# State-space mixer layer followed by a gated MLP, both with residuals

A Trainium2 kernel in raw Bass, and a series of changes to it. Each change is traced through the code, then its result is given.

The mixer phase walks eight blocks of 128 tokens for two batches: PE projects normalised input in ten events per block, ScalarE evacuates them, and VectorE and GpSimd build the decay products that PE applies in eight head groups per batch. Decay rows travel through DRAM into a ring of four slots, which SP refills as `ring_free` counts finished groups. Weights are split into a high and a low part, ScalarE making the first and VectorE or GpSimd the second. The MLP phase handles four blocks of 512 tokens, each over eleven tiles of the inner width. Every engine has its own program, with the first and last block peeled from a `Fori`, and inside a phase counting semaphores are the only order between the engines.

## The inputs

The reference program's inputs, by name, type and shape:

~~~text
L0_attn_hidden_states: float32 [2, 1024, 512]
L0_attn_residual: float32 [2, 512, 512]
L0_attn_W_in: float32 [512, 2368]
L0_attn_conv_w: float32 [1280, 4]
L0_attn_conv_b: float32 [1280]
L0_attn_A_log: float32 [64]
L0_attn_D: float32 [64]
L0_attn_dt_bias: float32 [64]
L0_attn_norm_w: float32 [1024]
L0_attn_W_out: float32 [1024, 512]
L0_attn_mup_vector: float32 [2368]
L0_ffn_gate_w: float32 [1408, 512]
L0_ffn_up_w: float32 [1408, 512]
L0_ffn_down_w: float32 [512, 1408]
L0_ffn_gate_s: float32 [1408]
L0_ffn_up_s: float32 [1408]
L0_ffn_down_s: float32 [512]
~~~

## The kernel

This version passes the check below. Parts that the changes do not touch are left out, as marked.

~~~python
import concourse.bass as bass
from concourse import mybir
from contextlib import ExitStack
import numpy as np
F32 = mybir.dt.float32
F32R = mybir.dt.float32r
I32 = mybir.dt.int32
ACT = mybir.ActivationFunctionType
ALU = mybir.AluOpType
P = 128
BATCH, LEN, HID = 2, 1024, 512
D_SSM, STATE, HEADS, TAPS = 1024, 128, 64, 4
HEAD = D_SSM // HEADS
INTER = 1408
EPS = 1e-5
BLOCKS = LEN // P
TOK = BATCH * P
KT = HID // P
ZT = D_SSM // P
CT = ZT + 2
PT = ZT + CT + 1
COLS = PT * P
GROUPS = 8
GH = HEADS // GROUPS
POOL_TILES = 3
RING = 4
EVENTS = 10
PIECES = EVENTS + ZT // 2
DT_AT = 2 * D_SSM + 2 * STATE
AHEAD = 1
LOGN = 12
C_MUP, C_CW, C_CB, C_D, C_NW, C_DTB, C_ALOG = 0, PT, PT + 4 * CT, PT + 5 * CT, PT + 5 * CT + ZT, PT + 5 * CT + 2 * ZT, PT + 5 * CT + 2 * ZT + 1
C_N = C_ALOG + 1
MT = INTER // P
BT = 512
NB = BATCH * LEN // BT
TT = BT // P
RAW_SLOTS = 3
# ... lines 39 to 44 left out
def mixer_phase(nc, x, w_in, w_out, packed, decay_dram, x1_dram):
    with ExitStack() as ctx:
        def sb(name, shape, dt=F32):
            return ctx.enter_context(nc.sbuf_tensor(name, shape, dt))
        def sem(name):
            return ctx.enter_context(nc.semaphore(name))
# ... lines 51 to 74 left out
        neg_a = sb("neg_a", [P, 1])
        stats, moments = sb("stats", [P, BATCH, 6]), sb("moments", [P, BATCH, 2])
        spread, rstd = sb("spread", [P, BATCH]), sb("rstd", [P, BATCH])
        gvar, rs = sb("gvar", [P, BATCH]), sb("rs", [P, BATCH])
        minus_half, eps = sb("minus_half", [P, BATCH]), sb("eps", [P, BATCH])
        ones, zero = sb("ones", [P, 1]), sb("zero", [P, 1])
        last_row = sb("last_row", [P, P])
        def pb(name, banks=1):
            return ctx.enter_context(nc.psum_tensor(name, [P, 512 * banks], F32))
        ps_proj = [pb("ps_proj0"), pb("ps_proj1")]
        ps_tok, ps_out = pb("ps_tok"), pb("ps_out")
        ps_x, ps_y = pb("ps_x", 2), pb("ps_y", 2)
        ps_whole, ps_ss = ps_tok[:, 2 * P:3 * P], ps_tok[:, 3 * P:3 * P + 1]
# ... lines 88 to 117 left out
            sem("ss_made"), sem("gvar_made"), sem("gvar_eps"), sem("rs_made"), sem("out_made"), sem("x1_made"))
        x_by_block = x.rearrange("b (i p) h -> i p b h", p=P)
        x1_by_block = x1_dram.rearrange("b (i p) h -> i p b h", p=P)
        w_in_t = w_in.rearrange("(k p) n -> p k n", p=P)
        w_out_t = w_out.rearrange("(k p) n -> p k n", p=P)
        log_c = log1p_coefficients()
        def event_tiles(e):
            if e == 0:
                return [PT - 1]
            if e == 1:
                return [2 * ZT, 2 * ZT + 1]
            if e < 6:
                return [ZT + 2 * (e - 2), ZT + 2 * (e - 2) + 1]
# ... lines 131 to 137 left out
        LANDED_X, EARLY, LANDED_XRES = 6, EVENTS + 1, EVENTS + 2
# ... lines 139 to 145 left out
        CONV_RUNS = [[ZT, ZT + 1], list(range(POOL_TILES)), list(range(POOL_TILES, ZT))]
        CONV_ORDER = [m for run in CONV_RUNS for m in run]
        TAP_AT = {mk: n for n, mk in enumerate((m, k) for run in (0, 2) for k in range(1, TAPS) for m in CONV_RUNS[run])}
        N_TAPS = len(TAP_AT)
        eye1 = eye[:, 0, :]
        flat = "p g t -> p (g t)"
        SLOT_USES = GROUPS // RING
        POOL_MIXES = (GROUPS - 3, GROUPS - 1)
        POOL_BLOCK = sum(POOL_MIXES)
        DVE_BLOCK = BATCH * GROUPS - POOL_BLOCK
# ... lines 156 to 159 left out
        def _(sp):
# ... lines 161 to 174 left out
            def store_decay(j):
                sp.wait_ge(decay_cut, j + 1)
                sp.dma_start(decay_dram[bass.ds(j, 1), :, :, :].rearrange("a b h t -> (a b h) t"), decay[:]).then_inc(decay_out, 16)
            def load_decays(i, b, g, opening=False):
                if not opening:
                    sp.wait_ge(ring_free, GROUPS * (2 * i + b) + g - RING + 1)
                src = decay_dram[bass.ds(i, 1), b, g * GH:(g + 1) * GH, :].rearrange("a h t -> a (h t)")
                sp.dma_start(ring[:, g % RING, :, :].rearrange(flat),
                             src.to_broadcast([P, GH * P])).then_inc(ring_in[g % RING], 16)
            def load_res(i, b, first):
                if first:
                    sp.wait_ge(lo_made, LANDED_XRES)
                else:
                    sp.wait_ge(x1_out[b], 16 * i)
                sp.dma_start(xres[:, b, :], x_by_block[bass.ds(i, 1), :, b, :].rearrange("a p h -> (a p) h")).then_inc(xres_in[b], 16)
            def body(i, first, last):
                if not last:
                    sp.wait_ge(xn_turned, 2 * i + 2)
                    sp.dma_start(xin[:], x_by_block[bass.ds(i + 1, 1)].rearrange("a p b h -> (a p) b h")).then_inc(x_in, 16)
                for g in range(RING, GROUPS):
                    load_decays(i, 0, g)
                load_res(i, 0, first)
                for g in range(RING):
                    load_decays(i, 1, g)
                for g in range(RING, GROUPS):
                    load_decays(i, 1, g)
                load_res(i, 1, first)
                if not last:
                    store_decay(i + 1)
                    sp.wait_ge(decay_out, 16 * i + 32)
                    for g in range(RING):
                        load_decays(i + 1, 0, g)
            sp.wait_ge(lo_made, LANDED_X)
            store_decay(0)
            sp.wait_ge(decay_out, 16)
# ... lines 210 to 216 left out
        def _(pool):
            pool.memset(minus_half[:], -0.5).then_inc(zeroed, 1)
            pool.memset(eye[:], 0.0).then_inc(zeroed, 1)
            pool.memset(last_row[:], 0.0).then_inc(zeroed, 1)
            pool.memset(cin[:, :, :, 0:TAPS - 1], 0.0).then_inc(zeroed, 1)
            pool.memset(zero[:], 0.0).then_inc(zeroed, 1)
            pool.memset(ones[:], 1.0).then_inc(zeroed, 1)
            pool.memset(eps[:], EPS).then_inc(zeroed, 1)
            pool.wait_ge(zeroed, 7)
            pool.affine_select(out=eye[:], in_=eye[:], compare_op=ALU.not_equal, fill=1.0, base=0,
                               pattern=[[0, GH], [-1, P]], channel_multiplier=1).then_inc(filled, 1)
            def norm_scale(j):
                pool.wait_ge(moments_made, 2 * j + 2)
                pool.tensor_tensor(spread[:], moments[:, :, 1], eps[:], ALU.add).then_inc(eps_added, 1)
                pool.wait_ge(eps_added, j + 1)
                pool.tensor_tensor(rstd[:], spread[:], minus_half[:], ALU.pow).then_inc(rstd_made, 1)
            def add_taps(j, k):
                n = (TAPS - 1) * j + k - 1
                pool.wait_ge(tap_scaled, n + 1)
                pool.wait_ge(tap_added, n)
                if k == 1:
                    pool.wait_ge(tap_first, CT * j + 2 + POOL_TILES)
                sums = cx[:, 0:POOL_TILES, :, :].rearrange("p m b t -> p (m b t)")
                pool.tensor_tensor(sums, sums, tap[:].rearrange("p m b t -> p (m b t)"), ALU.add).then_inc(tap_added, 1)
            norm_scale(0)
            pool.affine_select(out=last_row[:], in_=last_row[:], compare_op=ALU.not_equal, fill=1.0, base=1 - P,
                               pattern=[[0, P]], channel_multiplier=1).then_inc(filled, 1)
            pool.wait_ge(a_made, 1)
            pool.tensor_scalar(neg_a[:], neg_a[:], -1.0, None, ALU.mult).then_inc(a_negated, 1)
            for k in range(1, TAPS):
                add_taps(0, k)
            pool.wait_ge(lo_made, EARLY)
            pool.memset(xpad[:], 0.0).then_inc(zeroed, 1)
            pool.memset(state[:], 0.0).then_inc(zeroed, 1)
            def mix(i, b, g):
                c = 2 * i + b
                slot = ring[:, g % RING, :, :]
                pool.wait_ge(end_kept, GROUPS * c + g + 1)
                pool.wait_ge(tok_kept, c + 1)
                pool.tensor_tensor(slot, slot, tok_cb[b].unsqueeze(1).to_broadcast([P, GH, P]),
                                   ALU.mult).then_inc(mixed_pool, 1)
            def fade_state(i, b):
                pool.wait_ge(whole_kept, i + 1)
                pool.wait_ge(carry_made, 2 * i + b + 1)
                s = state[:, b, :].rearrange("p (h d) -> p h d", h=HEADS)
                pool.tensor_tensor(s, s, whole[:, b, :].unsqueeze(2).to_broadcast([P, HEADS, HEAD]),
                                   ALU.mult).then_inc(state_faded, 1)
            def fold_squares(c):
                pool.wait_ge(squared, c + 1)
                half = ZT // 2
                pool.tensor_tensor(gated[:, 0:half, :], gated[:, 0:half, :], gated[:, half:, :], ALU.add).then_inc(sq_folded, 1)
            def rms_scale(c, b):
                pool.wait_ge(gvar_made, c + 1)
                pool.tensor_tensor(gvar[:, b:b + 1], gvar[:, b:b + 1], eps[:, 0:1], ALU.add).then_inc(gvar_eps, 1)
                pool.wait_ge(gvar_eps, c + 1)
                pool.tensor_tensor(rs[:, b:b + 1], gvar[:, b:b + 1], minus_half[:, 0:1], ALU.pow).then_inc(rs_made, 1)
            def body(i, first, last):
                for b in range(BATCH):
                    prev = 2 * i + b - 1
                    opening = first and b == 0
                    for g in range(RING):
                        mix(i, b, g)
                        if g == 1 and b == 0 and not last:
                            norm_scale(i + 1)
                    if not last:
                        fade_state(i, b)
                    if not opening:
                        fold_squares(prev)
                    for g in range(RING, GROUPS):
                        if g < POOL_MIXES[b]:
                            mix(i, b, g)
                        if b == 1 and g < RING + TAPS - 1 and not last:
                            add_taps(i + 1, g - RING + 1)
                        if g == (RING if b == 0 else RING + 2) and not opening:
                            rms_scale(prev, 1 - b)
            body(0, True, False)
            with pool.Fori(1, BLOCKS - 1) as i:
                body(i, False, False)
            body(BLOCKS - 1, False, True)
            fold_squares(2 * BLOCKS - 1)
            rms_scale(2 * BLOCKS - 1, 1)
        @block.scalar
        def _(act):
            act.wait_ge(consts_in, 16)
            act.activation(neg_a[:], col(C_ALOG), ACT.Exp).then_inc(a_made, 1)
            def weight_hi(n):
                act.wait_ge(raw_in[n], 32 if n == 0 else 16)
                hi, lo, raw = piece(n)
                if n < EVENTS:
                    act.activation(hi, raw, ACT.Copy).then_inc(hi_made, 1)
                    return
                for k in range(2):
                    made = act.activation(hi[:, k, :], raw[:, k, :], ACT.Copy, scale=col(C_NW + 2 * (n - EVENTS) + k))
                made.then_inc(hi_made, 1)
            def norm_hi(j, b):
                act.wait_ge(xn_turned, 2 * j + b + 1)
                act.activation(xn_hi[:, :, b * P:(b + 1) * P], ps_proj[b][:].rearrange("p (k t) -> p k t", k=KT),
                               ACT.Copy).then_inc(xn_hi_made, 1)
            def evacuate(j, e):
                act.wait_ge(projected, EVENTS * j + e + 1)
                if e == 0:
                    act.wait_ge(dt_made, j)
                    for made, part, f in ((dt_abs, dt_e, ACT.Abs), (evacuated, dt_v, ACT.Relu)):
                        for b in range(BATCH):
                            r = slice(b * HEADS, (b + 1) * HEADS)
                            last = act.activation(part[r, :], ps_proj[0][r, b * P:(b + 1) * P], f,
                                                  bias=consts[r, C_DTB:C_DTB + 1], scale=consts[r, C_MUP + PT - 1:C_MUP + PT])
                        last.then_inc(made, 1)
                    act.wait_ge(dt_abs, j + 1)
                    act.activation(dt_e[:], dt_e[:], ACT.Exp, scale=-1.0).then_inc(dt_exp, 1)
                    return
                if e == 1:
                    act.wait_ge(halo_kept, j)
                if e == 6:
                    act.wait_ge(gate_made, 2 * j)
                for half, m in enumerate(event_tiles(e)):
                    src = ps_proj[e % 2][:, half * TOK:(half + 1) * TOK].rearrange("p (b t) -> p b t", b=BATCH)
                    if m < ZT:
                        made = act.activation(sz[:, m, :, :], src, ACT.Silu, scale=col(C_MUP + m))
                    else:
                        made = act.activation(cin[:, m - ZT, :, TAPS - 1:], src, ACT.Copy, scale=col(C_MUP + m))
                made.then_inc(evacuated, 1)
            def make_decay(j):
                act.wait_ge(dt_made, j + 1)
                act.wait_ge(decay_out, 16 * j)
                act.activation(decay[:], dt_run[:, 0, :], ACT.Exp, scale=neg_a[:]).then_inc(decay_made, 1)
            def first_taps(j, run):
                for m in CONV_RUNS[run]:
# ... lines 345 to 367 left out
            def keep_halo(j):
                act.wait_ge(tap_made, N_TAPS * (j + 1))
                act.wait_ge(tap_scaled, (TAPS - 1) * (j + 1))
                act.activation(cin[:, :, :, 0:TAPS - 1], cin[:, :, :, P:], ACT.Copy).then_inc(halo_kept, 1)
            def keep_tok(i, b):
                act.wait_ge(tok_turned, 2 * i + b + 1)
                at, width = (0, 4 * P) if b == 0 else (4 * P, 2 * P)
                act.activation(tok[:, at:at + width], ps_tok[:, 0:width], ACT.Copy).then_inc(tok_kept, 1)
# ... lines 376 to 379 left out
            def make_skip(i, b):
                act.wait_ge(conv_made, CT * (i + 1))
                act.wait_ge(y_made, 2 * i + b)
                for m in range(ZT):
                    made = act.activation(skip[:, m, :], cx[:, m, b, :], ACT.Copy, scale=col(C_D + m))
                made.then_inc(skip_made, 1)
            def gate_hi(c):
                act.wait_ge(gate_made, c + 1)
                act.wait_ge(out_made, c)
                act.activation(g_hi[:], gated[:], ACT.Copy).then_inc(g_hi_made, 1)
            def square(c):
                act.wait_ge(g_split, c + 1)
                act.activation(gated[:], gated[:], ACT.Square).then_inc(squared, 1)
            def mean_square(c, b):
                act.wait_ge(ss_made, c + 1)
                act.wait_ge(rs_made, c)
                act.activation(gvar[:, b:b + 1], ps_ss, ACT.Copy, scale=1.0 / D_SSM).then_inc(gvar_made, 1)
            def store_x1(i, b, c):
                act.wait_ge(x1_made, c + 1)
                act.dma_start(x1_by_block[bass.ds(i, 1), :, b, :].rearrange("a p h -> (a p) h"),
                              xres[:, b, :]).then_inc(x1_out[b], 16)
            def body(i, first, last):
                c = 2 * i
                keep_tok(i, 0)
                if not first:
                    gate_hi(c - 1)
                evacuate(i, 6)
                if not first:
                    make_skip(i, 0)
                evacuate(i, 7)
                if not first:
                    square(c - 1)
                    store_x1(i - 1, 0, c - 2)
                keep_whole(i)
                if first:
                    for n in range(EARLY, PIECES):
                        weight_hi(n)
                evacuate(i, 8)
                evacuate(i, 9)
                if not last:
                    norm_hi(i + 1, 0)
                    norm_hi(i + 1, 1)
                if not first:
                    mean_square(c - 1, 1)
                else:
                    act.wait_ge(lo_made, PIECES)
                    make_skip(i, 0)
                if not last:
                    evacuate(i + 1, 0)
                keep_tok(i, 1)
                gate_hi(c)
                if not last:
                    evacuate(i + 1, 1)
                make_skip(i, 1)
                square(c)
                if not first:
                    store_x1(i - 1, 1, c - 1)
                if not last:
                    evacuate(i + 1, 2)
                    first_taps(i + 1, 0)
                    make_decay(i + 1)
                    evacuate(i + 1, 3)
                    first_taps(i + 1, 1)
                    scale_taps(i + 1, 1)
                    evacuate(i + 1, 4)
                    scale_taps(i + 1, 2)
                    evacuate(i + 1, 5)
                    first_taps(i + 1, 2)
                    scale_taps(i + 1, 3)
                mean_square(c, 0)
                if not last:
                    for run in range(3):
                        conv_silu(i + 1, run)
                    keep_halo(i + 1)
            for n in range(3):
                weight_hi(n)
            norm_hi(0, 0)
            norm_hi(0, 1)
            weight_hi(3)
            weight_hi(4)
            act.wait_ge(zeroed, 7)
            evacuate(0, 0)
            weight_hi(5)
            evacuate(0, 1)
            first_taps(0, 0)
            act.wait_ge(a_negated, 1)
            make_decay(0)
# ... lines 467 to 482 left out
            keep_halo(0)
            act.wait_ge(lo_made, EVENTS)
            body(0, True, False)
            with act.Fori(1, BLOCKS - 1) as i:
# ... lines 487 to 497 left out
        def _(dve):
            def weight_lo(n):
                dve.wait_ge(hi_made, n + 1)
                hi, lo, raw = piece(n)
                if n < EVENTS:
                    dve.tensor_tensor(lo, raw, hi, ALU.subtract).then_inc(lo_made, 1)
                    return
                for k in range(2):
                    made = dve.scalar_tensor_tensor(lo[:, k, :], raw[:, k, :], col(C_NW + 2 * (n - EVENTS) + k),
                                                    hi[:, k, :], ALU.mult, ALU.subtract)
                made.then_inc(lo_made, 1)
            def norm_stats(j):
                dve.wait_ge(x_in, 16 * j + 16)
# ... lines 511 to 516 left out
            def normalise(j):
                dve.wait_ge(rstd_made, j + 1)
                for b in range(BATCH):
                    dve.tensor_scalar(xin[:, b, :], xin[:, b, :], moments[:, b, 0:1], rstd[:, b:b + 1],
                                      ALU.subtract, ALU.mult).then_inc(xn_made, 1)
            def norm_lo(j, b):
                dve.wait_ge(xn_hi_made, 2 * j + b + 1)
                t = slice(b * P, (b + 1) * P)
                dve.tensor_tensor(xn_lo[:, :, t], ps_proj[b][:].rearrange("p (k t) -> p k t", k=KT), xn_hi[:, :, t],
                                  ALU.subtract).then_inc(xn_split, 1)
            def softplus(j, opening=False):
                dve.wait_ge(dt_exp, j + 1)
                dve.tensor_scalar(dt_p[:], dt_e[:], log_c[-1], None, ALU.mult).then_inc(soft_step, 1)
                for n, c in enumerate(reversed(log_c[:-1])):
                    dve.wait_ge(soft_step, LOGN * j + n + 1)
                    dve.scalar_tensor_tensor(dt_p[:], dt_p[:], c, dt_e[:], ALU.add, ALU.mult).then_inc(soft_step, 1)
                dve.wait_ge(soft_step, LOGN * (j + 1))
                if not opening:
                    dve.wait_ge(tok_turned, 2 * j - 1)
                dve.tensor_tensor(dt_run[:, 0, :], dt_v[:], dt_p[:], ALU.add).then_inc(dt_made, 1)
            def run_decay(j):
                dve.wait_ge(decay_made, j + 1)
                dve.tensor_tensor_scan(dt_run[:, 1, :], decay[:], zero[:].to_broadcast([P, P]), 1.0,
                                       ALU.mult, ALU.add).then_inc(run_made, 1)
                dve.wait_ge(run_made, j + 1)
                dve.memset(decay[:, 0:1], 0.0).then_inc(decay_cut, 1)
            def conv_taps(j, run):
                for k in range(1, TAPS):
                    for m in CONV_RUNS[run]:
                        if k == 1:
                            dve.wait_ge(tap_first, CT * j + CONV_ORDER.index(m) + 1)
                        else:
                            dve.wait_ge(tap_made, N_TAPS * j + TAP_AT[m, k - 1] + 1)
                        dve.scalar_tensor_tensor(cx[:, m, :, :], cin[:, m, :, k:k + P], col(C_CW + 4 * m + k),
                                                 cx[:, m, :, :], ALU.mult, ALU.add).then_inc(tap_made, 1)
            by_pair = xpad[:].rearrange("p (q o) d -> p q (o d)", o=2)
            PAIR = HEADS // 2
# ... lines 554 to 561 left out
            def make_xpad(i, b):
                c = 2 * i + b
                dve.wait_ge(x_turned, c + 1)
                dve.wait_ge(tok_kept, c + 1)
                dve.wait_ge(ring_free, GROUPS * c)
                for odd in range(2):
                    dve.tensor_tensor(xpad_half(odd), by_head_half(ps_x[:], odd), pick(tok_dt[b], odd),
                                      ALU.mult).then_inc(xpad_made, 1)
            def scale_carry(i, b):
                dve.wait_ge(carry_made, 2 * i + b + 1)
                v = "p (h d) -> p h d"
                run = tok_run[b].unsqueeze(2).to_broadcast([P, HEADS, HEAD])
                dve.tensor_tensor(rows[:].rearrange(v, d=HEAD), ps_x[:].rearrange(v, d=HEAD), run,
                                  ALU.mult).then_inc(carry_scaled, 1)
            def scan(i, b, g):
                dve.wait_ge(ring_in[g % RING], 16 * (SLOT_USES * (2 * i + b) + g // RING + 1))
                slot = ring[:, g % RING, :, :].rearrange(flat)
                dve.tensor_tensor_scan(slot, slot, eye[:].rearrange(flat), 0.0, ALU.mult, ALU.add).then_inc(scanned, 1)
            def keep_end(i, b, g):
                dve.wait_ge(scanned, GROUPS * (2 * i + b) + g + 1)
                dve.tensor_copy(to_end[:, g * GH:(g + 1) * GH], ring[:, g % RING, :, P - 1]).then_inc(end_kept, 1)
            def mix(i, b, g):
                c = 2 * i + b
                slot = ring[:, g % RING, :, :]
                dve.wait_ge(end_kept, GROUPS * c + g + 1)
                dve.tensor_tensor(slot, slot, tok_cb[b].unsqueeze(1).to_broadcast([P, GH, P]),
                                  ALU.mult).then_inc(mixed, 1)
            def make_xw(i, b):
                c = 2 * i + b
                dve.wait_ge(end_kept, GROUPS * (c + 1))
                dve.wait_ge(carry_added, c + 1)
                for odd in range(2):
                    dve.tensor_tensor(by_head_half(rows[:], odd), xpad_half(odd), pick(to_end[:], odd),
                                      ALU.mult).then_inc(xw_made, 1)
            def update_state(c, b):
                dve.wait_ge(update_made, c + 1)
                dve.wait_ge(state_faded, c + 1)
                dve.tensor_tensor(state[:, b, :], state[:, b, :], ps_x[:], ALU.add).then_inc(state_made, 1)
            def make_y(c):
                dve.wait_ge(ring_free, GROUPS * (c + 1))
                dve.wait_ge(skip_made, c + 1)
                dve.wait_ge(ss_made, c)
                dve.tensor_tensor(gated[:].rearrange("p m t -> p (m t)"), skip[:].rearrange("p m t -> p (m t)"), ps_y[:],
                                  ALU.add).then_inc(y_made, 1)
            def gate(i, b, c):
                dve.wait_ge(y_made, c + 1)
                dve.wait_ge(evacuated, EVENTS * i + EVENTS)
                dve.tensor_tensor(gated[:], gated[:], sz[:, :, b, :], ALU.mult).then_inc(gate_made, 1)
            def gate_lo(c):
                dve.wait_ge(g_hi_made, c + 1)
                dve.tensor_tensor(g_lo[:], gated[:], g_hi[:], ALU.subtract).then_inc(g_split, 1)
            def make_x1(i, b, c):
                dve.wait_ge(out_made, c + 1)
                dve.wait_ge(rs_made, c + 1)
                dve.wait_ge(xres_in[b], 16 * i + 16)
                dve.scalar_tensor_tensor(xres[:, b, :], ps_out[:], rs[:, b:b + 1], xres[:, b, :],
                                         ALU.mult, ALU.add).then_inc(x1_made, 1)
            def scan_keep(i, b, g):
                scan(i, b, g)
                keep_end(i, b, g)
            def turn_over(i, b, first, last):
                opening = first and b == 0
                prev = 2 * i + b - 1
                scan_keep(i, b, 0)
                if not opening:
                    make_y(prev)
                    if not (last and b == 1):
                        update_state(prev, 1 - b)
                    gate(i if b else i - 1, 1 - b, prev)
                make_xpad(i, b)
                scan_keep(i, b, 1)
                scale_carry(i, b)
                if b == 0 and not last:
                    norm_stats(i + 1)
                if not first:
                    make_x1(i - 1, b, prev - 1)
                if not opening:
                    gate_lo(prev)
                scan_keep(i, b, 2)
                scan_keep(i, b, 3)
            def body(i, first, last):
                turn_over(i, 0, first, last)
                if not last:
                    normalise(i + 1)
                scan_keep(i, 0, 4)
                scan_keep(i, 0, 5)
                if first:
                    for n in range(EARLY, PIECES):
                        weight_lo(n)
                scan_keep(i, 0, 6)
                scan_keep(i, 0, 7)
                if not last:
                    norm_lo(i + 1, 0)
                    norm_lo(i + 1, 1)
                for g in range(POOL_MIXES[0], GROUPS):
                    mix(i, 0, g)
                make_xw(i, 0)
                turn_over(i, 1, first, last)
                if not last:
                    softplus(i + 1)
                scan_keep(i, 1, 4)
                if not last:
                    conv_taps(i + 1, 0)
                    run_decay(i + 1)
                for g in range(5, GROUPS):
                    scan_keep(i, 1, g)
                if not last:
                    conv_taps(i + 1, 2)
                for g in range(POOL_MIXES[1], GROUPS):
                    mix(i, 1, g)
                if not last:
                    make_xw(i, 1)
# ... lines 674 to 676 left out
            weight_lo(1)
            weight_lo(2)
            norm_lo(0, 0)
            norm_lo(0, 1)
            weight_lo(3)
            weight_lo(4)
            softplus(0, opening=True)
            weight_lo(5)
            conv_taps(0, 0)
            dve.wait_ge(filled, 2)
            run_decay(0)
            for n in range(6, EARLY):
                weight_lo(n)
            conv_taps(0, 2)
            dve.wait_ge(zeroed, 9)
            body(0, True, False)
            with dve.Fori(1, BLOCKS - 1) as i:
                body(i, False, False)
            body(BLOCKS - 1, False, True)
            c = 2 * BLOCKS - 1
            make_y(c)
# ... lines 698 to 702 left out
        def _(pe):
            def turn_xn(j, b, opening=False):
                pe.wait_ge(xn_made, 2 * j + b + 1)
                if not opening:
# ... lines 707 to 709 left out
                made.then_inc(xn_turned, 1)
            def project(j, e, halves=(0, 1)):
                tiles = event_tiles(e)
                for half in halves[:len(tiles)]:
# ... lines 714 to 724 left out
                    if m == tiles[-1]:
                        made.then_inc(projected, 1)
            def turn_tok(i, b, opening=False):
                pe.wait_ge(conv_made, CT * i + 2)
                pe.wait_ge(tok_kept, 2 * i + b)
# ... lines 730 to 736 left out
                else:
                    pe.wait_ge(whole_kept, i + 1)
                pe.matmul(ps_tok[:, P:2 * P], cx[:, ZT, b, :], cx[:, ZT + 1, b, :], start=True, stop=True).then_inc(tok_turned, 1)
            def turn_x(i, b, updated):
                pe.wait_ge(conv_made, CT * (i + 1))
# ... lines 742 to 765 left out
            def group(i, b, g):
                c = 2 * i + b
                if g < POOL_MIXES[b]:
                    pe.wait_ge(mixed_pool, POOL_BLOCK * i + b * POOL_MIXES[0] + g + 1)
                else:
                    pe.wait_ge(mixed, DVE_BLOCK * i + b * (GROUPS - POOL_MIXES[0]) + g - POOL_MIXES[b] + 1)
                for q in range(2):
                    for pair in range(GH // 2):
                        h = 2 * pair + q
                        made = pe.matmul(ps_y[32 * pair:32 * pair + 32, g * P:(g + 1) * P], xpad[:, g * GH + h, :],
                                         ring[:, g % RING, h, :], start=False, stop=(q == 1), skip_group_check=True)
                made.then_inc(ring_free, 1)
            def update(c, b):
                pe.wait_ge(xw_made, 2 * c + 2)
                for h in range(2):
                    made = pe.matmul(ps_x[:, h * 512:(h + 1) * 512], tok_b[b], rows[:, h * 512:(h + 1) * 512],
                                     start=True, stop=True)
                made.then_inc(update_made, 1)
            def project_out(c):
                pe.wait_ge(g_split, c + 1)
                pe.wait_ge(x1_made, c)
                if isinstance(c, int) and c == 0:
                    pe.wait_ge(lo_made, PIECES)
                for k in range(ZT):
                    pe.matmul(ps_out[:], g_hi[:, k, :], wout_hi[:, k, :], start=(k == 0), stop=False)
                    pe.matmul(ps_out[:], g_hi[:, k, :], wout_lo[:, k, :], start=False, stop=False)
                    made = pe.matmul(ps_out[:], g_lo[:, k, :], wout_hi[:, k, :], start=False, stop=(k == ZT - 1))
                made.then_inc(out_made, 1)
            def sum_squares(c, i, kept):
                pe.wait_ge(sq_folded, c + 1)
                pe.wait_ge(tok_kept, kept)
                pe.wait_ge(whole_kept, i + 1)
                for m in range(ZT // 2):
                    made = pe.matmul(ps_ss, gated[:, m, :], ones[:], start=(m == 0), stop=(m == ZT // 2 - 1))
                made.then_inc(ss_made, 1)
            def body(i, first, last):
# ... lines 802 to 817 left out
                project(i, 9)
                group(i, 0, 3)
                if not last:
                    turn_xn(i + 1, 0)
                    turn_xn(i + 1, 1)
                if not first:
                    project_out(c - 1)
                    sum_squares(c - 1, i, c + 1)
                group(i, 0, 4)
                group(i, 0, 5)
                if not last:
                    project(i + 1, 0)
                group(i, 0, 6)
                group(i, 0, 7)
                turn_tok(i, 1)
                if not last:
                    update(c, 0)
                    project(i + 1, 1, [0])
# ... lines 836 to 862 left out
            for e in range(6):
                pe.wait_ge(lo_made, e + 1)
                project(0, e)
            pe.wait_ge(filled, 2)
            pe.wait_ge(lo_made, EVENTS)
            body(0, True, False)
            with pe.Fori(1, BLOCKS - 1) as i:
# ... lines 870 to 874 left out
def mlp_phase(nc, x1_dram, gate_w, up_w, down_w, packed, down_s, out):
    with ExitStack() as ctx:
        def sb(name, shape, dt=F32):
            return ctx.enter_context(nc.sbuf_tensor(name, shape, dt))
        def sem(name):
            return ctx.enter_context(nc.semaphore(name))
# ... lines 881 to 897 left out
        pb = [ctx.enter_context(nc.psum_tensor(f"pb{n}", [P, BT], F32)) for n in range(8)]
# ... lines 899 to 931 left out
        def _(sp):
# ... lines 933 to 937 left out
            sp.dma_start(scales[:], packed).then_inc(scales_in, 16)
            sp.dma_start(scale_d[:], down_s.to_broadcast([P, HID])).then_inc(scales_in, 16)
            for n, (kind, m) in enumerate(pieces):
                if n == 2 * ahead:
                    sp.wait_ge(turned, TT)
                    load_x(1)
                if n >= RAW_SLOTS:
                    sp.wait_ge(lo_made, n - RAW_SLOTS + 1)
                src = down_t[:, m, :] if kind == "down" else (gate_t if kind == "gate" else up_t)[:, :, m * P:(m + 1) * P]
                sp.dma_start(piece(n, 0)[1], src).then_inc(raw_in[n % RAW_SLOTS], 16)
            def body(j, first, last):
                for t in range(TT):
                    if t == 1 and not (first or last):
                        sp.wait_ge(turned, TT * j + TT)
                        load_x(j + 1)
                    sp.wait_ge(stored[t % 2], AHEAD + 16 * (2 * j + t // 2))
                    sp.dma_start(res[:, t % 2, :], x_by_block[bass.ds(j, 1), :, t, :].rearrange("a p h -> (a p) h")).then_inc(res_in[t % 2], 16)
                    if t >= 1:
                        store(j, t - 1)
                store(j, TT - 1)
# ... lines 958 to 966 left out
            for n in range(2):
                sp.wait_ge(stored[n], AHEAD + 16 * 2 * NB)
        @block.gpsimd
        def _(pool):
            pool.sem_inc(out_ready, AHEAD)
            pool.memset(minus_half[:], -0.5).then_inc(zeroed, 1)
            pool.memset(eps[:], EPS).then_inc(zeroed, 1)
            pool.memset(eye[:], 0.0).then_inc(zeroed, 1)
            pool.wait_ge(zeroed, 3)
            pool.affine_select(out=eye[:], in_=eye[:], compare_op=ALU.not_equal, fill=1.0, base=0,
                               pattern=[[-1, P]], channel_multiplier=1).then_inc(filled, 1)
            def norm_scale(j):
                pool.wait_ge(moments_made, TT * j + TT)
                pool.tensor_tensor(spread[:], moments[:, :, 1], eps[:], ALU.add).then_inc(eps_added, 1)
                pool.wait_ge(eps_added, j + 1)
                pool.tensor_tensor(rstd[:], spread[:], minus_half[:], ALU.pow).then_inc(rstd_made, 1)
            def body(j, first, last):
                if not (first or last):
                    norm_scale(j + 1)
                for t in range(TT):
                    pool.wait_ge(down_scaled, AHEAD + TT * j + t + 1)
                    pool.wait_ge(res_in[t % 2], 16 * (2 * j + t // 2 + 1))
                    pool.tensor_tensor(res[:, t % 2, :], res[:, t % 2, :], hidden[:, t % 2, :], ALU.add).then_inc(out_ready, 1)
            norm_scale(0)
            for n in range(PIECES2):
                if n == with_tile[3][0]:
                    norm_scale(1)
                pool.wait_ge(hi_made, n + 1)
                lo, r = piece(n, 1)
                pool.tensor_tensor(lo, r, piece(n, 0)[0], ALU.subtract).then_inc(lo_made, 1)
            body(0, True, False)
            with pool.Fori(1, NB - 1) as j:
                body(j, False, False)
            body(NB - 1, False, True)
        @block.scalar
        def _(act):
            def weight_hi(n):
                act.wait_ge(raw_in[n % RAW_SLOTS], 16 * (n // RAW_SLOTS + 1))
                hi, r = piece(n, 0)
                act.activation(hi, r, ACT.Copy).then_inc(hi_made, 1)
            def norm_hi(j, t):
                act.wait_ge(turned, TT * j + t + 1)
                act.activation(xn_hi[:, :, t_cols(t)], ps_t[t % 2][:].rearrange("p (k t) -> p k t", k=KT), ACT.Copy).then_inc(xhi_made, 1)
            def body(j, first, last):
                for m in range(MT):
                    n = MT * j + m
                    if first:
                        for w in with_tile[m]:
                            weight_hi(w)
                    act.wait_ge(gu_made, n + 1)
                    if m >= 2:
                        act.wait_ge(hidden_made, AHEAD + n - 1)
                    else:
                        act.wait_ge(hidden_made, AHEAD + MT * j)
                    act.activation(silu_g[:, m % 2, :], ps_g[m % 2][:], ACT.Silu, scale=scales[:, m:m + 1]).then_inc(silu_made, 1)
                    act.wait_ge(hidden_made, AHEAD + n + 1)
                    act.activation(h_hi[:, m, :], hidden[:, m % 2, :], ACT.Copy).then_inc(hhi_made, 1)
                if not last:
                    for t in range(TT):
                        norm_hi(j + 1, t)
# ... lines 1027 to 1050 left out
            def norm_lo(j, t):
                dve.wait_ge(xhi_made, TT * j + t + 1)
                dve.tensor_tensor(xn_lo[:, :, t_cols(t)], ps_t[t % 2][:].rearrange("p (k t) -> p k t", k=KT),
                                  xn_hi[:, :, t_cols(t)], ALU.subtract).then_inc(split, 1)
# ... lines 1055 to 1064 left out
            def body(j, first, last):
                for m in range(MT):
                    n = MT * j + m
                    if first:
                        for w in with_tile[m]:
                            lo_part_max(w)
                        if m == MT - 2:
                            dve.wait_ge(max_made, PIECES2)
                            dve.tensor_reduce(lo_max[:, PIECES2:], lo_max[:, 0:PIECES2], mybir.AxisListType.X,
                                              ALU.max, apply_absolute_value=True).then_inc(max_made, 1)
                    dve.wait_ge(silu_made, n + 1)
                    if m >= 2:
                        dve.wait_ge(h_split, n - 1)
                    else:
                        dve.wait_ge(out_ready, AHEAD + TT * j)
                    dve.scalar_tensor_tensor(hidden[:, m % 2, :], ps_u[m % 2][:], scales[:, MT + m:MT + m + 1],
                                             silu_g[:, m % 2, :], ALU.mult, ALU.mult).then_inc(hidden_made, 1)
                    dve.wait_ge(hhi_made, n + 1)
                    dve.tensor_tensor(h_lo[:, m, :], hidden[:, m % 2, :], h_hi[:, m, :], ALU.subtract).then_inc(h_split, 1)
                    if first and m == MT - 1:
                        dve.wait_ge(row_in, 16)
                        dve.tensor_reduce(lo_any[:], lo_row[:], mybir.AxisListType.X, ALU.max, apply_absolute_value=True).then_inc(any_made, 1)
                    if m == 2 and not last:
                        norm(j + 1)
                    if m == 5 and not last:
                        normalise(j + 1)
                dve.wait_ge(h_split, MT * j + MT)
                scale_down(j, 0)
                scale_down(j, 1)
                if not last:
                    for t in range(TT):
                        norm_lo(j + 1, t)
                scale_down(j, 2)
                scale_down(j, 3)
# ... lines 1099 to 1178 left out
def kernel(**inputs):
# ... lines 1180 to 1182 left out
    A, M = "L0_attn_", "L0_ffn_"
# ... lines 1184 to 1201 left out
    d = {name: nc.dram_tensor(name, v.shape, mybir.dt.from_np(v.dtype), kind="ExternalInput").ap() for name, v in arrays.items()}
    out = nc.dram_tensor("out", (BATCH, LEN, HID), F32, kind="ExternalOutput").ap()
    decay_dram = nc.dram_tensor("decay_dram", (BLOCKS, BATCH, HEADS, P), F32, kind="Internal").ap()
    x1_dram = nc.dram_tensor("x1_dram", (BATCH, LEN, HID), F32, kind="Internal").ap()
# ... lines 1206 to 1210 left out
~~~

## The check

Each version is built for the chip and then run in the instruction-level simulator with its race detector on. The run must end, and the outputs must be finite and agree with the reference within bounds. A version can fail by a data race (a PSUM bank conflict among them), a semaphore race, a deadlock, NaN or inf, wrong values, a read of memory that it has not written, or a refusal by the build. The simulator fills memory that was never written with NaN and refuses most reads of bytes that still belong to an earlier tile.

## Change 1, to the kernel above

~~~diff
--- before.py
+++ after.py
@@ -419,14 +419,15 @@
                 if not last:
                     norm_hi(i + 1, 0)
                     norm_hi(i + 1, 1)
+                    evacuate(i + 1, 0)
                 if not first:
                     mean_square(c - 1, 1)
                 else:
                     act.wait_ge(lo_made, PIECES)
                     make_skip(i, 0)
-                if not last:
-                    evacuate(i + 1, 0)
                 keep_tok(i, 1)
+                if not last:
+                    make_decay(i + 1)
                 gate_hi(c)
                 if not last:
                     evacuate(i + 1, 1)
@@ -437,7 +438,6 @@
                 if not last:
                     evacuate(i + 1, 2)
                     first_taps(i + 1, 0)
-                    make_decay(i + 1)
                     evacuate(i + 1, 3)
                     first_taps(i + 1, 1)
                     scale_taps(i + 1, 1)
@@ -643,26 +643,25 @@
                 turn_over(i, 0, first, last)
                 if not last:
                     normalise(i + 1)
-                scan_keep(i, 0, 4)
-                scan_keep(i, 0, 5)
-                if first:
-                    for n in range(EARLY, PIECES):
-                        weight_lo(n)
-                scan_keep(i, 0, 6)
-                scan_keep(i, 0, 7)
-                if not last:
-                    norm_lo(i + 1, 0)
-                    norm_lo(i + 1, 1)
-                for g in range(POOL_MIXES[0], GROUPS):
-                    mix(i, 0, g)
+                for g in range(RING, GROUPS):
+                    scan_keep(i, 0, g)
+                    if g >= POOL_MIXES[0]:
+                        mix(i, 0, g)
+                    if g == GROUPS - 2 and first:
+                        for n in range(EARLY, PIECES):
+                            weight_lo(n)
+                    if g == GROUPS - 2 and not last:
+                        norm_lo(i + 1, 0)
+                        norm_lo(i + 1, 1)
                 make_xw(i, 0)
+                if not last:
+                    softplus(i + 1)
                 turn_over(i, 1, first, last)
                 if not last:
-                    softplus(i + 1)
+                    run_decay(i + 1)
                 scan_keep(i, 1, 4)
                 if not last:
                     conv_taps(i + 1, 0)
-                    run_decay(i + 1)
                 for g in range(5, GROUPS):
                     scan_keep(i, 1, g)
                 if not last:
@@ -781,12 +780,13 @@
                     made = pe.matmul(ps_x[:, h * 512:(h + 1) * 512], tok_b[b], rows[:, h * 512:(h + 1) * 512],
                                      start=True, stop=True)
                 made.then_inc(update_made, 1)
-            def project_out(c):
-                pe.wait_ge(g_split, c + 1)
-                pe.wait_ge(x1_made, c)
-                if isinstance(c, int) and c == 0:
-                    pe.wait_ge(lo_made, PIECES)
-                for k in range(ZT):
+            def project_out(c, tiles=range(ZT)):
+                if tiles[0] == 0:
+                    pe.wait_ge(g_split, c + 1)
+                    pe.wait_ge(x1_made, c)
+                    if isinstance(c, int) and c == 0:
+                        pe.wait_ge(lo_made, PIECES)
+                for k in tiles:
                     pe.matmul(ps_out[:], g_hi[:, k, :], wout_hi[:, k, :], start=(k == 0), stop=False)
                     pe.matmul(ps_out[:], g_hi[:, k, :], wout_lo[:, k, :], start=False, stop=False)
                     made = pe.matmul(ps_out[:], g_lo[:, k, :], wout_hi[:, k, :], start=False, stop=(k == ZT - 1))
~~~

ScalarE's evacuate(i + 1, 0) and make_decay(i + 1) and VectorE's softplus(i + 1) and run_decay(i + 1) move earlier, VectorE's mixes interleave with its scans, and project_out gains a tiles argument. Two things are to be checked: whether PE can reach project(i + 1, 0) without work ScalarE now places after evacuate(i + 1, 0), and whether dt_run is overwritten only after block i's readers finish.

PE runs `project_out`, `sum_squares`, groups 4 and 5, then `project(i + 1, 0)`. From ScalarE these use `gate_hi(c - 1)`, `square(c - 1)`, `keep_tok(i, 0)`, `keep_whole(i)` and both `norm_hi` calls, all in front of the moved evacuation. Group 4 needs GpSimd's mix 4, which precedes `rms_scale`, the consumer of the later `mean_square(c - 1, 1)`. Group 5 needs `mixed` at 4i + 1, from VectorE's mix 5, now ahead of `norm_lo`. `make_skip(0, 0)` serves `make_y(0)` in `turn_over(0, 1)`. PE needs nothing behind the evacuation.

`softplus(i + 1)` waits for `tok_turned` at 2(i + 1) - 1 = 2i + 1, the increment of `turn_tok(i, 0)`. `keep_tok` copies four blocks for b = 0 and two for b = 1; the extra two match the two planes of `dt_run`, whose 128 rows hold both batches. The other reader, `make_decay(i)`, was awaited by `run_decay(i)` through `decay_made`. `run_decay(i + 1)` stands further down VectorE's queue, and its `make_decay(i + 1)` asks only for `dt_made` and the finished store of the old decay. Both planes are overwritten after their readers.

Verdict: it passes the check.

Result: the version passed the check.

## Change 2, to the kernel above

~~~diff
--- before.py
+++ after.py
@@ -980,8 +980,8 @@
                 pool.tensor_tensor(spread[:], moments[:, :, 1], eps[:], ALU.add).then_inc(eps_added, 1)
                 pool.wait_ge(eps_added, j + 1)
                 pool.tensor_tensor(rstd[:], spread[:], minus_half[:], ALU.pow).then_inc(rstd_made, 1)
-            def body(j, first, last):
-                if not (first or last):
+            def body(j, last):
+                if not last:
                     norm_scale(j + 1)
                 for t in range(TT):
                     pool.wait_ge(down_scaled, AHEAD + TT * j + t + 1)
@@ -989,15 +989,12 @@
                     pool.tensor_tensor(res[:, t % 2, :], res[:, t % 2, :], hidden[:, t % 2, :], ALU.add).then_inc(out_ready, 1)
             norm_scale(0)
             for n in range(PIECES2):
-                if n == with_tile[3][0]:
-                    norm_scale(1)
                 pool.wait_ge(hi_made, n + 1)
                 lo, r = piece(n, 1)
                 pool.tensor_tensor(lo, r, piece(n, 0)[0], ALU.subtract).then_inc(lo_made, 1)
-            body(0, True, False)
-            with pool.Fori(1, NB - 1) as j:
-                body(j, False, False)
-            body(NB - 1, False, True)
+            with pool.Fori(0, NB - 1) as j:
+                body(j, False)
+            body(NB - 1, True)
         @block.scalar
         def _(act):
             def weight_hi(n):
~~~

In the MLP phase, GpSimd's norm_scale(1) moves from the weight-piece loop to the start of body(0), and blocks 0 to NB - 2 become one Fori. Two things are to be checked: whether VectorE's normalise(1) can get its rstd_made without weight pieces that depend on VectorE passing it, and whether norm_scale runs once per block with the moments_made and eps_added counts it waits for.

VectorE's tile loop in `body(0)` calls `normalise(j + 1)` at m = 5, which needs the second `rstd_made`. Only `norm_scale(1)` gives it, and GpSimd now reaches that call after `for n in range(PIECES2)`, each trip of which waits for `hi_made` at n + 1. ScalarE makes those pieces at the top of each tile, `for w in with_tile[m]`, spread over the tiles; VectorE first asks for all `PIECES2` at tile MT - 2 = 9.

VectorE stops at m = 5 with tiles 0 to 5 of `hidden` written, so `hidden_made` stands at AHEAD + 6 = 7. ScalarE goes on to tile 6 and stops at `act.wait_ge(hidden_made, AHEAD + n + 1)`, which asks for 8. The pieces of the later tiles never get their high part, GpSimd stays in the weight loop on `hi_made`, `norm_scale(1)` is never issued, and VectorE never leaves `normalise(1)`.

The counts themselves fit: `norm_scale(0)` and three trips, j = 0 to 2, make four calls for NB = 4, with `eps_added` at 1 to 4 and `moments_made` at 4 to 16. The order alone closes the circle.

Verdict: it deadlocks.

Result: the version deadlocked.

~~~text
DeadlockException: Deadlock detected!
simulate(): machine quiescent with 59 timeline(s) still parked — deadlock:
  core 0 I-3830: parked on SemWait { wait: SyncWait { sync_type: semaphore, id: 190, ant_name: Some("wlo_made"), wait_mode: sem_ge_imm, wait_value: Some(26), wait_reg: None }, receive_overhead_ns: 0 }
  core 0 I-4009: parked on SemWait { wait: SyncWait { sync_type: semaphore, id: 189, ant_name: Some("whi_made"), wait_mode: sem_ge_imm, wait_value: Some(26), wait_reg: None }, receive_overhead_ns: 35 }
  core 0 I-4011: parked on DeviceAcquire { device: Engine { engine: Pool, component: WAIT_STAGE }, role: OTHER, parts: DeviceParts { mask: 65535, mode: 0 } }
  core 0 I-4013: parked on DeviceAcquire { device: Engine { engine: Pool, component: WAIT_STAGE }, role: OTHER, parts: DeviceParts { mask: 65535, mode: 0 } }
[cut]
~~~

## Change 3, on top of change 1

~~~diff
--- before.py
+++ after.py
@@ -790,7 +790,8 @@
                     pe.matmul(ps_out[:], g_hi[:, k, :], wout_hi[:, k, :], start=(k == 0), stop=False)
                     pe.matmul(ps_out[:], g_hi[:, k, :], wout_lo[:, k, :], start=False, stop=False)
                     made = pe.matmul(ps_out[:], g_lo[:, k, :], wout_hi[:, k, :], start=False, stop=(k == ZT - 1))
-                made.then_inc(out_made, 1)
+                if tiles[-1] == ZT - 1:
+                    made.then_inc(out_made, 1)
             def sum_squares(c, i, kept):
                 pe.wait_ge(sq_folded, c + 1)
                 pe.wait_ge(tok_kept, kept)
@@ -821,12 +822,14 @@
                     turn_xn(i + 1, 0)
                     turn_xn(i + 1, 1)
                 if not first:
-                    project_out(c - 1)
+                    project_out(c - 1, range(ZT // 2))
+                if not last:
+                    project(i + 1, 0)
+                if not first:
+                    project_out(c - 1, range(ZT // 2, ZT))
                     sum_squares(c - 1, i, c + 1)
                 group(i, 0, 4)
                 group(i, 0, 5)
-                if not last:
-                    project(i + 1, 0)
                 group(i, 0, 6)
                 group(i, 0, 7)
                 turn_tok(i, 1)
~~~

PE's project_out(c - 1) is split into two halves with project(i + 1, 0) between them, ahead of group(i, 0, 4), and out_made is incremented only after the last tile. Two things are to be checked: whether the partial sum in ps_out survives project(i + 1, 0), and whether everything project(i + 1, 0) waits for can arrive before group(i, 0, 4) and group(i, 0, 5) run.

`ps_out` is 512 fp32 wide, a whole 2 KiB bank, and `evacuate(i + 1, 0)` takes its event from `ps_proj[0]`, another bank. The PSUM page of the Trainium skill says that a starting matmul clears written-bits only in the bank it writes. In `ps_out` only k = 0 has `start`, in the first half; k = 4 to 7 add to bits still set. `out_made` comes once, with tile 7, and the skill's TensorE page has matmuls complete in program order. `gate_hi(c)` waits for `out_made` at c, so `g_hi` stays whole between the halves. The partial sum survives.

The projection's input comes from `norm_lo(i + 1, 0)` and `norm_lo(i + 1, 1)`, which VectorE issues after scans 4, 5, 6 and mixes 5, 6. Loads for those scans wait for `ring_free` at 16i + 1, 2 and 3, that is groups 0 to 2. The mixes wait for VectorE's own `end_kept`. `xn_hi_made` comes from `norm_hi`, fed by the `turn_xn` calls just ahead on PE, and in the first block `weight_hi` precedes both. None of this uses group 4 or 5, so the projection can run ahead of them.

Verdict: it passes the check.

Result: the version passed the check.

## Change 4, on top of change 3

~~~diff
--- before.py
+++ after.py
@@ -78,6 +78,7 @@
         gvar, rs = sb("gvar", [P, BATCH]), sb("rs", [P, BATCH])
         minus_half, eps = sb("minus_half", [P, BATCH]), sb("eps", [P, BATCH])
         ones, zero = sb("ones", [P, 1]), sb("zero", [P, 1])
+        log_terms = sb("log_terms", [P, LOGN])
         last_row = sb("last_row", [P, P])
         def pb(name, banks=1):
             return ctx.enter_context(nc.psum_tensor(name, [P, 512 * banks], F32))
@@ -121,6 +122,8 @@
         w_in_t = w_in.rearrange("(k p) n -> p k n", p=P)
         w_out_t = w_out.rearrange("(k p) n -> p k n", p=P)
         log_c = log1p_coefficients()
+        ZEROED = 7 + LOGN
+        SOFT_STEPS = 2 * LOGN - 1
         def event_tiles(e):
             if e == 0:
                 return [PT - 1]
@@ -222,7 +225,9 @@
             pool.memset(zero[:], 0.0).then_inc(zeroed, 1)
             pool.memset(ones[:], 1.0).then_inc(zeroed, 1)
             pool.memset(eps[:], EPS).then_inc(zeroed, 1)
-            pool.wait_ge(zeroed, 7)
+            for n, c in enumerate(log_c):
+                pool.memset(log_terms[:, n:n + 1], c).then_inc(zeroed, 1)
+            pool.wait_ge(zeroed, ZEROED)
             pool.affine_select(out=eye[:], in_=eye[:], compare_op=ALU.not_equal, fill=1.0, base=0,
                                pattern=[[0, GH], [-1, P]], channel_multiplier=1).then_inc(filled, 1)
             def norm_scale(j):
@@ -230,6 +235,22 @@
                 pool.tensor_tensor(spread[:], moments[:, :, 1], eps[:], ALU.add).then_inc(eps_added, 1)
                 pool.wait_ge(eps_added, j + 1)
                 pool.tensor_tensor(rstd[:], spread[:], minus_half[:], ALU.pow).then_inc(rstd_made, 1)
+            def softplus(j, opening=False):
+                def term(n):
+                    return log_terms[:, n:n + 1].to_broadcast([P, P])
+                pool.wait_ge(dt_exp, j + 1)
+                pool.tensor_tensor(dt_p[:], dt_e[:], term(LOGN - 1), ALU.mult).then_inc(soft_step, 1)
+                done = 1
+                for n in reversed(range(LOGN - 1)):
+                    pool.wait_ge(soft_step, SOFT_STEPS * j + done)
+                    pool.tensor_tensor(dt_p[:], dt_p[:], term(n), ALU.add).then_inc(soft_step, 1)
+                    pool.wait_ge(soft_step, SOFT_STEPS * j + done + 1)
+                    pool.tensor_tensor(dt_p[:], dt_p[:], dt_e[:], ALU.mult).then_inc(soft_step, 1)
+                    done += 2
+                pool.wait_ge(soft_step, SOFT_STEPS * (j + 1))
+                if not opening:
+                    pool.wait_ge(tok_turned, 2 * j - 1)
+                pool.tensor_tensor(dt_run[:, 0, :], dt_v[:], dt_p[:], ALU.add).then_inc(dt_made, 1)
             def add_taps(j, k):
                 n = (TAPS - 1) * j + k - 1
                 pool.wait_ge(tap_scaled, n + 1)
@@ -243,6 +264,7 @@
                                pattern=[[0, P]], channel_multiplier=1).then_inc(filled, 1)
             pool.wait_ge(a_made, 1)
             pool.tensor_scalar(neg_a[:], neg_a[:], -1.0, None, ALU.mult).then_inc(a_negated, 1)
+            softplus(0, opening=True)
             for k in range(1, TAPS):
                 add_taps(0, k)
             pool.wait_ge(lo_made, EARLY)
@@ -289,6 +311,8 @@
                             add_taps(i + 1, g - RING + 1)
                         if g == (RING if b == 0 else RING + 2) and not opening:
                             rms_scale(prev, 1 - b)
+                    if b == 0 and not last:
+                        softplus(i + 1)
             body(0, True, False)
             with pool.Fori(1, BLOCKS - 1) as i:
                 body(i, False, False)
@@ -426,11 +450,10 @@
                     act.wait_ge(lo_made, PIECES)
                     make_skip(i, 0)
                 keep_tok(i, 1)
-                if not last:
+                gate_hi(c)
+                if not last:
+                    evacuate(i + 1, 1)
                     make_decay(i + 1)
-                gate_hi(c)
-                if not last:
-                    evacuate(i + 1, 1)
                 make_skip(i, 1)
                 square(c)
                 if not first:
@@ -654,8 +677,6 @@
                         norm_lo(i + 1, 0)
                         norm_lo(i + 1, 1)
                 make_xw(i, 0)
-                if not last:
-                    softplus(i + 1)
                 turn_over(i, 1, first, last)
                 if not last:
                     run_decay(i + 1)
@@ -679,7 +700,6 @@
             norm_lo(0, 1)
             weight_lo(3)
             weight_lo(4)
-            softplus(0, opening=True)
             weight_lo(5)
             conv_taps(0, 0)
             dve.wait_ge(filled, 2)
@@ -687,7 +707,7 @@
             for n in range(6, EARLY):
                 weight_lo(n)
             conv_taps(0, 2)
-            dve.wait_ge(zeroed, 9)
+            dve.wait_ge(zeroed, ZEROED + 2)
             body(0, True, False)
             with dve.Fori(1, BLOCKS - 1) as i:
                 body(i, False, False)
~~~

The softplus calls move from VectorE to GpSimd with coefficients in log_terms, make_decay(i + 1) moves after evacuate(i + 1, 1), and ScalarE's wait for zeroed at 7 stays. Two things are to be checked: whether that wait still covers every memset ScalarE's following work depends on, and whether the projected count for evacuate(i + 1, 1) needs no VectorE work queued behind run_decay(i + 1).

The first seven memsets cover `minus_half`, `eye`, `last_row`, the head of `cin`, `zero`, `ones` and `eps`; the twelve for `log_terms` come after them. By the GPSIMD page of the Trainium skill, an instruction completes when all eight cores have finished it, and each core takes instructions in queue order, so a count of 7 means those seven. ScalarE's taps need the fourth, the zero columns of `cin`. `log_terms` is read only by GpSimd's `softplus`, behind `pool.wait_ge(zeroed, ZEROED)` at 19. VectorE's wait moves to 21, for `xpad` and `state`. The wait at 7 covers what ScalarE uses.

Behind `run_decay(i + 1)` VectorE has scan 4, then `conv_taps(i + 1, 0)`. The taps wait for `first_taps(i + 1, 0)`, which ScalarE issues after `evacuate(i + 1, 1)`. Scan 4 reaches PE through GpSimd's mix 4, behind `fold_squares(prev)` and so behind `square(c)`, also after that evacuation. PE's order is that of the version it starts from, which has the same two constraints. `make_decay(i + 1)` needs GpSimd's `softplus(i + 1)`, ahead of `mix(i, 1, 0)`. No VectorE work behind `run_decay` is needed for the count.

Verdict: it passes the check.

Result: the version passed the check.
